# A change to a kernel

A Trainium2 kernel in Tile for eight cores. Each change is traced through the code before it is run; then its result is given, and at the end why.

## The inputs

From the reference program:

~~~python
kernel_name = 'mk_conv_preact_d2_conv_nchw256_r4_8675ad'
~~~

The reference program's inputs, by name, type and shape, before any split over the cores:

~~~text
x: bfloat16 [32, 64, 56, 56]
L0_conv_weight: bfloat16 [64, 64, 3, 3]
L0_conv_scale: bfloat16 [64]
L1_conv_v_reduce: bfloat16 [16, 64]
L1_conv_g_reduce: bfloat16 [16]
L1_conv_b_reduce: bfloat16 [16]
L1_conv_bn_gamma: bfloat16 [16]
L1_conv_bn_beta: bfloat16 [16]
L1_conv_bn_mean: bfloat16 [16]
L1_conv_bn_var: bfloat16 [16]
L1_conv_v_span: bfloat16 [784, 16]
L1_conv_g_span: bfloat16 [784]
L1_conv_b_span: bfloat16 [784]
~~~

## The kernel

This version passes the check below.

~~~python
import contextlib
import numpy as np
import ml_dtypes
from concourse import bass, mybir
from concourse.libnrt import PhysicalAddress, logical_to_physical_core_id, get_dma_mask_from_physical
BF = mybir.dt.bfloat16
F32 = mybir.dt.float32
AF = mybir.ActivationFunctionType
OP = mybir.AluOpType
E = mybir.EngineType
NP = 119
NQ = 117
NPC = 19
CHUNKS = [(0, 0, 1), (0, 1, 2), (0, 3, 3), (0, 6, 2), (1, 0, 3), (1, 3, 3), (1, 6, 1), (1, 7, 1)]
MAXR = 3
EPS = 1e-5
def input_shard_spec():
    return {"x": (("core_a", "core_b", "hbm"), None, None, None)}
def kernel(tc, ins, outs):
    nc = tc.nc
    out = outs[0]
    x = ins["x"]
    ident_d = nc.inline_tensor(np.eye(128, dtype=np.float32).astype(ml_dtypes.bfloat16), name="c_ident")
    pa = np.zeros((128, 128), np.float32)
    pb = np.zeros((128, 2, 128), np.float32)
    for i in range(128):
        for j in range(128):
            if i // 2 == j // 2:
                pa[i, j] = 0.5
            if (i % 64) // 2 == (j % 64) // 2:
                pb[i, j // 64, j] = 0.25
    pair_d = nc.inline_tensor(np.concatenate([pa, pb.reshape(128, 256)], axis=1), name="c_pair")
    e17 = np.zeros((17, NP), np.float32)
    mk = np.zeros((NP, 7), np.float32)
    for f in range(7):
        for j in range(17):
            e17[j, f * 17 + j] = 1.0
            mk[f * 17 + j, 6 - f] = 1.0
    e17_d = nc.inline_tensor(e17, name="c_e17")
    mk_d = nc.inline_tensor(mk, name="c_mask")
    Wp = nc.dram_tensor("wp_tab", [11, 16, 19 * 17], BF)
    Xd = [nc.dram_tensor(f"xpatch{P}", [3, 1241, 128], BF) for P in range(2)]
    recv = [nc.dram_tensor(f"recv{k}", [7, 128, 392 * n], BF) for k, (P, r0, n) in enumerate(CHUNKS)]
    with contextlib.ExitStack() as st:
        cpool = st.enter_context(tc.tile_pool(name="const", bufs=1))
        xpool = st.enter_context(tc.tile_pool(name="xp", bufs=1))
        wk = st.enter_context(tc.tile_pool(name="wk", bufs=2))
        xtp = st.enter_context(tc.tile_pool(name="xt", bufs=2))
        up = st.enter_context(tc.tile_pool(name="u", bufs=3))
        pu = st.enter_context(tc.psum_pool(name="pu", bufs=3))
        po = st.enter_context(tc.psum_pool(name="po", bufs=2))
        xin = [xpool.tile([128, 56, 56], BF, name=f"xin{P}") for P in range(2)]
        for P in range(2):
            for h in range(2):
                nc.sync.dma_start(out=xin[P][:, 28 * h:28 * h + 28, :].rearrange("p h w -> p (h w)"),
                                  in_=x[2 * P:2 * P + 2, :, 28 * h:28 * h + 28, :].rearrange("b c h w -> (b c) (h w)"))
        pair = cpool.tile([128, 384], F32, name="pair")
        nc.scalar.dma_start(out=pair[:, :128], in_=pair_d[:, :128])
        cw = cpool.tile([64, 64, 9], BF, name="cw")
        nc.scalar.dma_start(out=cw[:], in_=ins["L0_conv_weight"][:].rearrange("o i kh kw -> o i (kh kw)"))
        csc = cpool.tile([64, 1], BF, name="csc")
        nc.scalar.dma_start(out=csc[:], in_=ins["L0_conv_scale"][:].rearrange("(p o) -> p o", o=1))
        ident = cpool.tile([128, 128], BF, name="ident")
        nc.scalar.dma_start(out=ident[:], in_=ident_d[:])
        epst = cpool.tile([128, 2], F32, name="epst")
        nc.vector.memset(epst[:, 0:1], EPS)
        nc.scalar.activation(out=epst[:, 1:2], in_=epst[:, 0:1], func=AF.Sqrt)
        vs = cpool.tile([112, 7, 16], BF, name="vs")
        nc.sync.dma_start(out=vs[:], in_=ins["L1_conv_v_span"][:].rearrange("(ki q) j -> q ki j", ki=7))
        gs = cpool.tile([112, 7], BF, name="gs")
        nc.sync.dma_start(out=gs[:], in_=ins["L1_conv_g_span"][:].rearrange("(ki q) -> q ki", ki=7), allow_slow_non_contiguous=True)
        bs = cpool.tile([112, 7], BF, name="bs")
        nc.sync.dma_start(out=bs[:], in_=ins["L1_conv_b_span"][:].rearrange("(ki q) -> q ki", ki=7), allow_slow_non_contiguous=True)
        vr = cpool.tile([16, 64], BF, name="vr")
        nc.sync.dma_start(out=vr[:], in_=ins["L1_conv_v_reduce"][:])
        sm = cpool.tile([16, 6], BF, name="sm")
        for i, n in enumerate(("g_reduce", "b_reduce", "bn_gamma", "bn_beta", "bn_mean", "bn_var")):
            nc.sync.dma_start(out=sm[:, i:i + 1], in_=ins["L1_conv_" + n][:].rearrange("(p o) -> p o", o=1))
        e17t = cpool.tile([17, NP], F32, name="e17t")
        nc.sync.dma_start(out=e17t[:], in_=e17_d[:])
        mask = cpool.tile([NP, 7], F32, name="mask")
        nc.sync.dma_start(out=mask[:], in_=mk_d[:])
        nc.sync.dma_start(out=pair[:, 128:], in_=pair_d[:, 128:])
        xs = [[xpool.tile([128, 30, 58], BF, name=f"xs{P}{h}") for h in range(2)] for P in range(2)]
        x1n = [xpool.tile([128, 56, 60], BF, name=f"x1n{P}") for P in range(2)]
        x1 = [xpool.tile([128, 56, 56], BF, name=f"x1_{P}") for P in range(2)]
        for P in range(2):
            for h in range(2):
                nc.gpsimd.memset(xs[P][h][:, 29 * h:29 * h + 1, :], 0.0)
                nc.gpsimd.memset(xs[P][h][:, :, 0:58:57], 0.0)
        zt = cpool.tile([128, 384], BF, name="zt")
        nc.gpsimd.memset(zt[:], 0.0)
        for P in range(2):
            nc.gpsimd.memset(x1n[P][:, :, 56:60], 0.0)
        zv = zt[:].rearrange("p (w c) -> p w c", w=3)
        nc.gpsimd.dma_start(out=Wp[0:2].rearrange("k g f -> (k g) f"), in_=zt[:32, :323])
        nc.gpsimd.dma_start(out=Wp[9:11].rearrange("k g f -> (k g) f"), in_=zt[:32, :323])
        for P in range(2):
            nc.gpsimd.dma_start(out=Xd[P][:, 0:61, :].rearrange("w r c -> r w c"), in_=zv[:61])
            nc.gpsimd.dma_start(out=Xd[P][:, 1181:1241, :].rearrange("w r c -> r w c"), in_=zv[:60])
        sgw = cpool.tile([64, 9, 2, 64], BF, name="sgw")
        dsc = cpool.tile([64, 64], BF, name="dsc")
        wc = cpool.tile([128, 9, 64], BF, name="wc")
        def conv_weights():
            for h in range(2):
                nc.scalar.activation(out=sgw[:, :, h, :], in_=cw[:].rearrange("o i k -> o k i"), func=AF.Sign)
            nc.vector.tensor_tensor(out=dsc[:], in0=ident[:64, :64], in1=csc[:, 0:1].to_broadcast([64, 64]), op=OP.mult)
            ptw = pu.tile([128, 2, 512], F32, name="pu_t")
            for k in range(9):
                nc.tensor.matmul(ptw[:, k // 8, (k % 8) * 64:(k % 8) * 64 + 64], lhsT=sgw[:, k, :, :].rearrange("o h i -> o (h i)"),
                                 rhs=dsc[:], start=True, stop=True)
            nc.vector.tensor_copy(out=wc[:].rearrange("p k o -> p (k o)"), in_=ptw[:].rearrange("p a b -> p (a b)")[:, :576])
        R = {}
        load = [0.0, 0.0]
        sums = [cpool.tile([128, 2], F32, name=f"sums{P}") for P in range(2)]
        negm = [cpool.tile([128, 1], F32, name=f"negm{P}") for P in range(2)]
        def mean(P):
            for h in range(2):
                nc.vector.tensor_scalar(out=x1[P][:, 28 * h:28 * h + 28, :], in0=xin[P][:, 28 * h:28 * h + 28, :], scalar1=1.0, scalar2=0.0,
                                        op0=OP.mult, op1=OP.add, accum_out=sums[P][:, h:h + 1])
            pm = po.tile([128, 512], F32, name="po_t")
            for h in range(2):
                nc.tensor.matmul(pm[:, :1], lhsT=pair[:, 0:128], rhs=sums[P][:, h:h + 1], start=(h == 0), stop=(h == 1))
            nc.vector.tensor_scalar(out=negm[P][:], in0=pm[:, :1], scalar1=-1.0 / 3136.0, scalar2=None, op0=OP.mult)
        def sign(P, h):
            for (o0, o1, r0) in (((1, 29, 0), (29, 30, 28)) if h == 0 else ((0, 29, 27),)):
                nc.scalar.activation(out=xs[P][h][:, o0:o1, 1:57], in_=xin[P][:, r0:r0 + o1 - o0, :], func=AF.Sign,
                                     bias=negm[P][:, :1], scale=1.0)
        stats = {}
        def conv(P, c):
            if c == 0:
                stats[P] = wk.tile([128, 2, 4, 6], F32, name="stats")
            h, l0 = c // 2, 14 * (c % 2)
            pc = pu.tile([128, 2, 512], F32, name="pu_t")
            for k in range(10):
                for b in range(2):
                    for s_ in range(2):
                        if k < 9:
                            kh, kw = k // 3, k % 3
                            lhsT = wc[64 * b:64 * b + 64, k, :]
                            rhs = xs[P][h][64 * b:64 * b + 64, l0 + 7 * s_ + kh:l0 + 7 * s_ + kh + 7, kw:kw + 56]
                        else:
                            lhsT = ident[64 * b:64 * b + 64, 64 * b:64 * b + 64]
                            rhs = xin[P][64 * b:64 * b + 64, 14 * c + 7 * s_:14 * c + 7 * s_ + 7, :]
                        nc.tensor.matmul(pc[64 * s_:64 * s_ + 64, b, :392], lhsT=lhsT, rhs=rhs, start=(k == 0), stop=(k == 9))
                yield
            for b in range(2):
                for s_ in range(2):
                    nc.scalar.copy(out=x1[P][64 * b:64 * b + 64, 14 * c + 7 * s_:14 * c + 7 * s_ + 7, :].rearrange("p h w -> p (h w)"),
                                   in_=pc[64 * s_:64 * s_ + 64, b, :392])
                nc.vector.bn_stats(out=stats[P][:, b, c, :], in_=pc[:, b, :392])
        def normalize(P):
            mv = wk.tile([128, 2, 2], F32, name="mv")
            for b in range(2):
                nc.vector.bn_aggr(out=mv[:, b, :], in_=stats[P][:, b].rearrange("p a b -> p (a b)"))
            msq = wk.tile([128, 2], F32, name="msq")
            nc.vector.tensor_tensor(out=msq[:], in0=mv[:, :, 0], in1=mv[:, :, 0], op=OP.mult)
            nc.vector.tensor_tensor(out=mv[:, :, 1], in0=mv[:, :, 1], in1=msq[:], op=OP.add)
            yield
            pm = po.tile([128, 512], F32, name="po_t")
            for b in range(2):
                nc.tensor.matmul(pm[:, :2], lhsT=pair[:, 128 + 128 * b:256 + 128 * b], rhs=mv[:, b, :], start=(b == 0), stop=(b == 1))
            g = wk.tile([128, 5], F32, name="g5")
            nc.vector.tensor_copy(out=g[:, 0:2], in_=pm[:, :2])
            nc.vector.scalar_tensor_tensor(out=g[:, 2:3], in0=g[:, 0:1], scalar=g[:, 0:1], in1=g[:, 1:2], op0=OP.mult, op1=OP.subtract)
            yield
            nc.scalar.activation(out=g[:, 2:3], in_=g[:, 2:3], func=AF.Sqrt, scale=-1.0, bias=epst[:, 0:1])
            yield
            nc.vector.reciprocal(out=g[:, 3:4], in_=g[:, 2:3])
            nc.vector.scalar_tensor_tensor(out=g[:, 4:5], in0=g[:, 0:1], scalar=-1.0, in1=g[:, 3:4], op0=OP.mult, op1=OP.mult)
            for h in range(2):
                (nc.vector if P == 0 else nc.gpsimd).tensor_scalar(out=x1n[P][:, 28 * h:28 * h + 28, 0:56], in0=x1[P][:, 28 * h:28 * h + 28, :],
                                        scalar1=g[:, 3:4], scalar2=g[:, 4:5], op0=OP.mult, op1=OP.add)
            yield
        def transposes(P, h):
            xf = x1n[P][:].rearrange("p h w -> p (h w)")
            pt2 = pu.tile([128, 2, 8, 128], BF, name="pu_t")
            pt1 = po.tile([128, 8, 128], BF, name="po_t")
            xts = wk.tile([112, 3, 5, 128], BF, name="xts")
            for b in range(3):
                pt = pt2[:, b] if b < 2 else pt1[:]
                for k in range(5):
                    o = 1680 * h + 3 * k + b
                    nc.tensor.transpose(pt[:112, k, :], xf[:, o:min(o + 15 * 112, 3360):15], ident[:])
                src = pt[:112, :5, :].rearrange("p k c -> p (k c)")
                dst = xts[:, b].rearrange("p k c -> p (k c)")
                yield
                nc.vector.tensor_copy(out=dst, in_=src)
                load[1] += 400
                nc.sync.dma_start(out=Xd[P][b, 61 + 560 * h:621 + 560 * h, :].rearrange("(p k) c -> p (k c)", k=5), in_=dst)
        def rmaps(P):
            pr = pu.tile([128, 2, 512], F32, name="pu_t")
            xr = x1n[P][:].rearrange("p (r f) (a t) -> p f t r a", f=7, t=3)
            for tt in range(3):
                for f in range(7):
                    for b in range(2):
                        nc.tensor.matmul(pr[:NP, b, 152 * tt:152 * tt + 152].rearrange("p (r a) -> p r a", a=NPC),
                                         lhsT=WR[64 * b:64 * b + 64, 17 * f:17 * f + NP],
                                         rhs=xr[64 * b:64 * b + 64, f, 2 - tt, :, 0:NPC], start=(f == 0), stop=(f == 6),
                                         skip_group_check=True)
                    if f % 4 == 3:
                        yield
                yield
            r = wk.tile([NP, 2, 456], BF, name="r", bufs=1)
            nc.scalar.activation(out=r[:], in_=pr[:NP, :, :456], func=AF.Relu, bias=stv[:, 1:2], scale=stv[:, 0:1])
            R[P] = xpool.tile([NP, 7, 2, 3, 152], BF, name=f"R{P}")
            eng = nc.vector if P == 0 else nc.gpsimd
            load[0] += 811
            for n in range(7):
                eng.tensor_scalar(out=R[P][:, n].rearrange("p b t m -> p (b t m)"), in0=r[:].rearrange("p b m -> p (b m)"),
                                  scalar1=mask[:, n:n + 1], scalar2=None, op0=OP.mult)
        U = {}
        def load_xt(k):
            P, r0, nr = CHUNKS[k]
            xt = xtp.tile([NQ, MAXR, NPC, 128], BF, name="xt")
            s = Xd[P][0:1, 0, :]
            for rr in range(nr):
                for p in range(3):
                    srcap = bass.AP(tensor=s.tensor, offset=p * 1241 * 128 + 7 * (r0 + rr) * 20 * 128,
                                    ap=[[20 * 128, 13], [128, 3], [1, NPC * 128]])
                    nc.sync.dma_start(out=xt[39 * p:39 * p + 39, rr].rearrange("p n c -> p (n c)"), in_=srcap)
            return xt
        def ugen(k, tt, xt):
            nr = CHUNKS[k][2]
            u = up.tile([NP, MAXR * NPC, 128], BF, name="U")
            U[(k, tt)] = u
            m = nr * NPC * 2
            xv = xt[:, :nr].rearrange("p r n (b c) -> p (r n b) c", b=2)
            uv = u[:, :nr * NPC].rearrange("p n (b c) -> p (n b) c", b=2)
            for gp in range(8):
                ps = pu.tile([128, 2, 512], F32, name="pu_t")
                for gi in range(2):
                    g = 2 * gp + gi
                    nc.tensor.matmul(ps[:NP, gi, :4 * m].rearrange("p (n d) -> p n d", d=4), lhsT=T[:, tt, g, :],
                                     rhs=xv[:, :, 4 * g:4 * g + 4], start=True, stop=True)
                dst = uv[:, :, 8 * gp:8 * gp + 8].rearrange("p m (g d) -> p g m d", g=2)
                src = ps[:NP, :, :4 * m].rearrange("p g (m d) -> p g m d", d=4)
                ca, cd = 8 * m * 0.833 + 51, 8 * m * 1.04 + 65
                if load[0] + ca <= load[1] + cd:
                    nc.scalar.copy(out=dst, in_=src)
                    load[0] += ca
                else:
                    nc.vector.tensor_copy(out=dst, in_=src)
                    load[1] += cd
                yield
        def reduce(k, tt):
            P, r0, nr = CHUNKS[k]
            u = U.pop((k, tt))
            t = 2 - tt
            wn = NPC if 3 * (NPC - 1) + t < 56 else NPC - 1
            for rr in range(nr):
                ps = po.tile([128, 512], F32, name="po_t")
                for n in range(wn):
                    nc.tensor.matmul(ps[:, 14 * n:14 * n + 14].rearrange("p (b f) -> p b f", b=2), lhsT=u[:, rr * NPC + n, :],
                                     rhs=R[P][:, :, :, tt, (r0 + rr) * NPC + n].rearrange("p f b -> p b f"), start=True, stop=True,
                                     skip_group_check=True)
                    if n % 7 == 6:
                        yield
                for b in range(2):
                    src = ps[64 * b:64 * b + 64, :14 * wn].rearrange("p (w b f) -> p b f w", b=2, f=7)[:, b]
                    dst = x1[P][64 * b:64 * b + 64, 7 * (r0 + rr):7 * (r0 + rr) + 7, t:56:3]
                    nc.vector.tensor_tensor(out=dst, in0=src, in1=dst, op=OP.add)
                    load[1] += 133 * 1.04 + 65
                yield
        def drive(*gens, side=None):
            gens = [g for g in gens if g is not None]
            while gens:
                for g in list(gens):
                    try:
                        next(g)
                    except StopIteration:
                        gens.remove(g)
                if side is not None:
                    next(side, None)
        def steps(g, n):
            for _ in range(n):
                next(g, None)
        def reduce_weights():
            sq = cpool.tile([16, 64], F32, name="sq")
            ssr = cpool.tile([16, 1], F32, name="ssr")
            nc.vector.tensor_tensor(out=sq[:], in0=vr[:], in1=vr[:], op=OP.mult)
            nc.vector.tensor_reduce(out=ssr[:], in_=sq[:], axis=mybir.AxisListType.X, op=OP.add)
            nc.scalar.activation(out=ssr[:], in_=ssr[:], func=AF.Sqrt)
            nc.vector.reciprocal(out=ssr[:], in_=ssr[:])
            nc.vector.tensor_tensor(out=ssr[:], in0=ssr[:], in1=sm[:, 0:1], op=OP.mult)
            wrd = cpool.tile([16, 2, 64], BF, name="wrd")
            for h in range(2):
                nc.vector.tensor_scalar(out=wrd[:, h, :], in0=vr[:], scalar1=ssr[:, :1], scalar2=None, op0=OP.mult)
            pw = po.tile([128, 512], F32, name="po_t")
            nc.tensor.matmul(pw[:, :16], lhsT=wrd[:].rearrange("j h c -> j (h c)"), rhs=ident[:16, :16], start=True, stop=True)
            WR = cpool.tile([128, 221], BF, name="WR")
            nc.gpsimd.memset(WR[:], 0.0)
            nc.vector.tensor_copy(out=WR[:, 102:118], in_=pw[:, :16])
            st17 = cpool.tile([17, 2], F32, name="st17")
            nc.gpsimd.memset(st17[:, 0:1], 0.0)
            nc.gpsimd.memset(st17[:, 1:2], 1.0)
            tmp16 = cpool.tile([16, 2], F32, name="tmp16")
            nc.scalar.activation(out=tmp16[:, 0:1], in_=sm[:, 5:6], func=AF.Sqrt, bias=epst[:16, 0:1])
            nc.vector.reciprocal(out=tmp16[:, 0:1], in_=tmp16[:, 0:1])
            nc.vector.tensor_tensor(out=st17[:16, 0:1], in0=tmp16[:, 0:1], in1=sm[:, 2:3], op=OP.mult)
            nc.vector.tensor_tensor(out=tmp16[:, 1:2], in0=sm[:, 1:2], in1=sm[:, 4:5], op=OP.subtract)
            nc.vector.tensor_tensor(out=tmp16[:, 1:2], in0=tmp16[:, 1:2], in1=st17[:16, 0:1], op=OP.mult)
            nc.vector.tensor_tensor(out=st17[:16, 1:2], in0=tmp16[:, 1:2], in1=sm[:, 3:4], op=OP.add)
            pst = po.tile([128, 512], F32, name="po_t")
            nc.tensor.matmul(pst[:NP, :2], lhsT=e17t[:], rhs=st17[:], start=True, stop=True)
            stv = cpool.tile([NP, 2], F32, name="stv")
            nc.vector.tensor_copy(out=stv[:], in_=pst[:NP, :2])
            return WR, stv
        def span_weights():
            sqs = cpool.tile([112, 7, 16], F32, name="sqs")
            ss = cpool.tile([112, 7], F32, name="ss")
            nc.vector.tensor_tensor(out=sqs[:], in0=vs[:], in1=vs[:], op=OP.mult)
            nc.vector.tensor_reduce(out=ss[:], in_=sqs[:], axis=mybir.AxisListType.X, op=OP.add)
            nc.scalar.activation(out=ss[:], in_=ss[:], func=AF.Sqrt)
            nc.vector.reciprocal(out=ss[:], in_=ss[:])
            nc.vector.tensor_tensor(out=ss[:], in0=ss[:], in1=gs[:], op=OP.mult)
            Wt = cpool.tile([112, 19, 17], BF, name="Wt")
            nc.gpsimd.memset(Wt[:], 0.0)
            nc.vector.tensor_tensor(out=Wt[:, 6:13, 0:16], in0=vs[:], in1=ss[:].unsqueeze(2).to_broadcast([112, 7, 16]), op=OP.mult)
            nc.vector.tensor_copy(out=Wt[:, 6:13, 16], in_=bs[:])
            nc.sync.dma_start(out=Wp[2:9].rearrange("k g f -> (k g) f"), in_=Wt[:].rearrange("p e j -> p (e j)"))
            T = cpool.tile([NQ, 3, 16, NP], BF, name="T")
            for qw in range(9):
                a, p = qw // 3, qw % 3
                src = Wp[0:1, :, 0:NP]
                srcap = bass.AP(tensor=src.tensor, offset=qw * 16 * 323, ap=[[17, 13], [323, 48], [1, NP]])
                nc.sync.dma_start(out=T[39 * p + a:39 * p + 39:3, :, :, :].rearrange("q t g f -> q (t g) f"), in_=srcap)
            return T
        ms = tc.manual_schedule(engines={E.PE, E.Activation, E.DVE, E.SP})
        ms.__enter__()
        mean(0)
        conv_weights()
        sign(0, 0)
        mean(1)
        sign(0, 1)
        sign(1, 0)
        T = span_weights()
        drive(conv(0, 0))
        sign(1, 1)
        drive(conv(0, 1))
        WR, stv = reduce_weights()
        drive(conv(0, 2))
        drive(conv(0, 3))
        cv = [conv(1, c) for c in range(4)]
        nm = normalize(0)
        next(nm)
        steps(cv[0], 5)
        next(nm)
        next(nm)
        steps(cv[0], 4)
        drive(nm)
        tr = transposes(0, 0)
        drive(tr)
        drive(cv[0])
        drive(transposes(0, 1))
        xts_ = {0: load_xt(0)}
        drive(cv[1])
        drive(rmaps(0))
        xts_[1] = load_xt(1)
        drive(cv[2])
        drive(cv[3])
        def side():
            yield from normalize(1)
            for _ in range(24):
                yield
            for h in range(2):
                yield from transposes(1, h)
            yield from rmaps(1)
        sd = side()
        with tc.collective(replica_groups=[list(range(8))], shared_outs=[r_[:] for r_ in recv], sems=len(CHUNKS)) as cc:
            def send(k):
                P, r0, nr = CHUNKS[k]
                src = x1[P][:, 7 * r0:7 * (r0 + nr), :].rearrange("p h w -> p (h w)")
                for arm in tc.SwitchCoreId([E.Pool, E.SP], n=256):
                    rank = arm.logical % 8
                    base = arm.logical - rank
                    dst_p = logical_to_physical_core_id(base, arm.node_id_4)
                    pa_ = PhysicalAddress.from_phys(dst_p, node_id=arm.node_id_4)
                    if rank == 0:
                        if k == 0:
                            cc.wait_entry_barrier(synchronizes=[r_[:] for r_ in recv])
                        nc.sync.dma_start(out=out[2 * P:2 * P + 2, :, 7 * r0:7 * (r0 + nr), :].rearrange("b c h w -> (b c) (h w)"), in_=src)
                        inc = 0
                        for r in range(1, 8):
                            sp = logical_to_physical_core_id(base + r, arm.node_id_4)
                            inc += bin(get_dma_mask_from_physical(sp, dst_p)).count("1")
                        for j in ([k - 1] if k else []) + ([k] if k == len(CHUNKS) - 1 else []):
                            Pj, rj, nj = CHUNKS[j]
                            cc.wait_inc(cc.sems[j], inc, acquire=[recv[j][:]])
                            dstap = bass.AP(tensor=out[0:1, 0:1, 0:1, 0:1].tensor, offset=(4 + 2 * Pj) * 64 * 3136 + 7 * rj * 56,
                                            ap=[[3136, 128], [4 * 64 * 3136, 7], [1, 392 * nj]])
                            nc.sync.dma_start(out=dstap, in_=recv[j][:].rearrange("r p f -> p r f"))
                    else:
                        cc.remote_dma(recv[k][rank - 1], src, remote_sem=cc.sems[k], pid=pa_.pnc, routing_id=pa_.rid,
                                      dma_engine_mask=get_dma_mask_from_physical(int(arm) % 128, dst_p))
            prev = None
            for k in range(len(CHUNKS)):
                if k + 1 < len(CHUNKS) and k + 1 not in xts_:
                    xts_[k + 1] = load_xt(k + 1)
                for tt in range(3):
                    drive(ugen(k, tt, xts_[k]), reduce(*prev) if prev else None, side=sd)
                    if prev and prev[1] == 2:
                        send(prev[0])
                    prev = (k, tt)
            drive(reduce(*prev))
            send(prev[0])
        ms.__exit__(None, None, None)
~~~

## The check

Each version is built for the chip and then run in the instruction-level simulator with its race detector on. The run must end, and the outputs must be finite and agree with the reference within bounds. A version can fail by a data race, a semaphore race, a deadlock, NaN or inf, wrong values, a read of memory that it has not written, or a refusal by the build. The simulator fills memory that was never written with NaN and refuses most reads of bytes that still belong to an earlier tile. Tile gives a tile its slot at its first write; tiles of one tag take their slots in the order in which the code first writes them, while other ready work may be reordered; a deadlock over slots is found when the kernel is built.

## Change 1, to the kernel above

~~~diff
--- before.py
+++ after.py
@@ -47,25 +47,39 @@
         wk = st.enter_context(tc.tile_pool(name="wk", bufs=2))
         xtp = st.enter_context(tc.tile_pool(name="xt", bufs=2))
         up = st.enter_context(tc.tile_pool(name="u", bufs=3))
-        pu = st.enter_context(tc.psum_pool(name="pu", bufs=3))
-        po = st.enter_context(tc.psum_pool(name="po", bufs=2))
+        ps8 = st.enter_context(tc.psum_pool(name="ps8", bufs=1))
+        rot = [0, 0]
+        def banks2():
+            j = (rot[0] + 1) // 2 % 3
+            rot[0] = 2 * ((rot[0] + 1) // 2) + 2
+            return ps8.tile([128, 2, 512], F32, name=f"pair{j}", offset=4096 * j)
+        def bank_of6(dt=F32):
+            j = rot[0] % 6
+            rot[0] += 1
+            return ps8.tile([128, 2048 // mybir.dt.size(dt)], dt, name=f"one{j}_{mybir.dt.size(dt)}", offset=2048 * j)
+        def bank_small():
+            j = 6 + rot[1] % 2
+            rot[1] += 1
+            return ps8.tile([128, 512], F32, name=f"small{j}", offset=2048 * j)
         xin = [xpool.tile([128, 56, 56], BF, name=f"xin{P}") for P in range(2)]
-        for P in range(2):
+        def load_x(P):
             for h in range(2):
                 nc.sync.dma_start(out=xin[P][:, 28 * h:28 * h + 28, :].rearrange("p h w -> p (h w)"),
                                   in_=x[2 * P:2 * P + 2, :, 28 * h:28 * h + 28, :].rearrange("b c h w -> (b c) (h w)"))
-        pair = cpool.tile([128, 384], F32, name="pair")
-        nc.scalar.dma_start(out=pair[:, :128], in_=pair_d[:, :128])
-        cw = cpool.tile([64, 64, 9], BF, name="cw")
-        nc.scalar.dma_start(out=cw[:], in_=ins["L0_conv_weight"][:].rearrange("o i kh kw -> o i (kh kw)"))
+        load_x(0)
         csc = cpool.tile([64, 1], BF, name="csc")
         nc.scalar.dma_start(out=csc[:], in_=ins["L0_conv_scale"][:].rearrange("(p o) -> p o", o=1))
         ident = cpool.tile([128, 128], BF, name="ident")
         nc.scalar.dma_start(out=ident[:], in_=ident_d[:])
+        cw = cpool.tile([64, 64, 9], BF, name="cw")
+        nc.scalar.dma_start(out=cw[:], in_=ins["L0_conv_weight"][:].rearrange("o i kh kw -> o i (kh kw)"))
+        pair = cpool.tile([128, 384], F32, name="pair")
+        nc.scalar.dma_start(out=pair[:, :128], in_=pair_d[:, :128])
         epst = cpool.tile([128, 2], F32, name="epst")
         nc.vector.memset(epst[:, 0:1], EPS)
         nc.scalar.activation(out=epst[:, 1:2], in_=epst[:, 0:1], func=AF.Sqrt)
         vs = cpool.tile([112, 7, 16], BF, name="vs")
+        load_x(1)
         nc.sync.dma_start(out=vs[:], in_=ins["L1_conv_v_span"][:].rearrange("(ki q) j -> q ki j", ki=7))
         gs = cpool.tile([112, 7], BF, name="gs")
         nc.sync.dma_start(out=gs[:], in_=ins["L1_conv_g_span"][:].rearrange("(ki q) -> q ki", ki=7), allow_slow_non_contiguous=True)
@@ -82,7 +96,8 @@
         nc.sync.dma_start(out=mask[:], in_=mk_d[:])
         nc.sync.dma_start(out=pair[:, 128:], in_=pair_d[:, 128:])
         xs = [[xpool.tile([128, 30, 58], BF, name=f"xs{P}{h}") for h in range(2)] for P in range(2)]
-        x1n = [xpool.tile([128, 56, 60], BF, name=f"x1n{P}") for P in range(2)]
+        x1f = [xpool.tile([128, 3600], BF, name=f"x1n{P}") for P in range(2)]
+        x1n = [t[:, :3360].rearrange("p (h w) -> p h w", w=60) for t in x1f]
         x1 = [xpool.tile([128, 56, 56], BF, name=f"x1_{P}") for P in range(2)]
         for P in range(2):
             for h in range(2):
@@ -92,6 +107,7 @@
         nc.gpsimd.memset(zt[:], 0.0)
         for P in range(2):
             nc.gpsimd.memset(x1n[P][:, :, 56:60], 0.0)
+            nc.gpsimd.memset(x1f[P][:, 3360:], 0.0)
         zv = zt[:].rearrange("p (w c) -> p w c", w=3)
         nc.gpsimd.dma_start(out=Wp[0:2].rearrange("k g f -> (k g) f"), in_=zt[:32, :323])
         nc.gpsimd.dma_start(out=Wp[9:11].rearrange("k g f -> (k g) f"), in_=zt[:32, :323])
@@ -101,11 +117,12 @@
         sgw = cpool.tile([64, 9, 2, 64], BF, name="sgw")
         dsc = cpool.tile([64, 64], BF, name="dsc")
         wc = cpool.tile([128, 9, 64], BF, name="wc")
-        def conv_weights():
+        def conv_weights_a():
             for h in range(2):
                 nc.scalar.activation(out=sgw[:, :, h, :], in_=cw[:].rearrange("o i k -> o k i"), func=AF.Sign)
             nc.vector.tensor_tensor(out=dsc[:], in0=ident[:64, :64], in1=csc[:, 0:1].to_broadcast([64, 64]), op=OP.mult)
-            ptw = pu.tile([128, 2, 512], F32, name="pu_t")
+        def conv_weights_b():
+            ptw = banks2()
             for k in range(9):
                 nc.tensor.matmul(ptw[:, k // 8, (k % 8) * 64:(k % 8) * 64 + 64], lhsT=sgw[:, k, :, :].rearrange("o h i -> o (h i)"),
                                  rhs=dsc[:], start=True, stop=True)
@@ -118,7 +135,8 @@
             for h in range(2):
                 nc.vector.tensor_scalar(out=x1[P][:, 28 * h:28 * h + 28, :], in0=xin[P][:, 28 * h:28 * h + 28, :], scalar1=1.0, scalar2=0.0,
                                         op0=OP.mult, op1=OP.add, accum_out=sums[P][:, h:h + 1])
-            pm = po.tile([128, 512], F32, name="po_t")
+        def mean_pair(P):
+            pm = bank_small()
             for h in range(2):
                 nc.tensor.matmul(pm[:, :1], lhsT=pair[:, 0:128], rhs=sums[P][:, h:h + 1], start=(h == 0), stop=(h == 1))
             nc.vector.tensor_scalar(out=negm[P][:], in0=pm[:, :1], scalar1=-1.0 / 3136.0, scalar2=None, op0=OP.mult)
@@ -131,7 +149,7 @@
             if c == 0:
                 stats[P] = wk.tile([128, 2, 4, 6], F32, name="stats")
             h, l0 = c // 2, 14 * (c % 2)
-            pc = pu.tile([128, 2, 512], F32, name="pu_t")
+            pc = [bank_of6() for _ in range(2)]
             for k in range(10):
                 for b in range(2):
                     for s_ in range(2):
@@ -142,13 +160,17 @@
                         else:
                             lhsT = ident[64 * b:64 * b + 64, 64 * b:64 * b + 64]
                             rhs = xin[P][64 * b:64 * b + 64, 14 * c + 7 * s_:14 * c + 7 * s_ + 7, :]
-                        nc.tensor.matmul(pc[64 * s_:64 * s_ + 64, b, :392], lhsT=lhsT, rhs=rhs, start=(k == 0), stop=(k == 9))
+                        nc.tensor.matmul(pc[b][64 * s_:64 * s_ + 64, :392], lhsT=lhsT, rhs=rhs, start=(k == 0), stop=(k == 9))
                 yield
             for b in range(2):
                 for s_ in range(2):
-                    nc.scalar.copy(out=x1[P][64 * b:64 * b + 64, 14 * c + 7 * s_:14 * c + 7 * s_ + 7, :].rearrange("p h w -> p (h w)"),
-                                   in_=pc[64 * s_:64 * s_ + 64, b, :392])
-                nc.vector.bn_stats(out=stats[P][:, b, c, :], in_=pc[:, b, :392])
+                    dst = x1[P][64 * b:64 * b + 64, 14 * c + 7 * s_:14 * c + 7 * s_ + 7, :].rearrange("p h w -> p (h w)")
+                    src = pc[b][64 * s_:64 * s_ + 64, :392]
+                    if b == 1 and s_ == 1:
+                        nc.vector.tensor_copy(out=dst, in_=src)
+                    else:
+                        nc.scalar.copy(out=dst, in_=src)
+                nc.vector.bn_stats(out=stats[P][:, b, c, :], in_=pc[b][:, :392])
         def normalize(P):
             mv = wk.tile([128, 2, 2], F32, name="mv")
             for b in range(2):
@@ -157,7 +179,7 @@
             nc.vector.tensor_tensor(out=msq[:], in0=mv[:, :, 0], in1=mv[:, :, 0], op=OP.mult)
             nc.vector.tensor_tensor(out=mv[:, :, 1], in0=mv[:, :, 1], in1=msq[:], op=OP.add)
             yield
-            pm = po.tile([128, 512], F32, name="po_t")
+            pm = bank_small()
             for b in range(2):
                 nc.tensor.matmul(pm[:, :2], lhsT=pair[:, 128 + 128 * b:256 + 128 * b], rhs=mv[:, b, :], start=(b == 0), stop=(b == 1))
             g = wk.tile([128, 5], F32, name="g5")
@@ -173,15 +195,12 @@
                                         scalar1=g[:, 3:4], scalar2=g[:, 4:5], op0=OP.mult, op1=OP.add)
             yield
         def transposes(P, h):
-            xf = x1n[P][:].rearrange("p h w -> p (h w)")
-            pt2 = pu.tile([128, 2, 8, 128], BF, name="pu_t")
-            pt1 = po.tile([128, 8, 128], BF, name="po_t")
             xts = wk.tile([112, 3, 5, 128], BF, name="xts")
             for b in range(3):
-                pt = pt2[:, b] if b < 2 else pt1[:]
+                pt = bank_of6(BF)[:].rearrange("p (k c) -> p k c", c=128)
                 for k in range(5):
                     o = 1680 * h + 3 * k + b
-                    nc.tensor.transpose(pt[:112, k, :], xf[:, o:min(o + 15 * 112, 3360):15], ident[:])
+                    nc.tensor.transpose(pt[:, k, :], x1f[P][:, o:o + 15 * 127 + 1:15], ident[:])
                 src = pt[:112, :5, :].rearrange("p k c -> p (k c)")
                 dst = xts[:, b].rearrange("p k c -> p (k c)")
                 yield
@@ -189,20 +208,19 @@
                 load[1] += 400
                 nc.sync.dma_start(out=Xd[P][b, 61 + 560 * h:621 + 560 * h, :].rearrange("(p k) c -> p (k c)", k=5), in_=dst)
         def rmaps(P):
-            pr = pu.tile([128, 2, 512], F32, name="pu_t")
-            xr = x1n[P][:].rearrange("p (r f) (a t) -> p f t r a", f=7, t=3)
+            pr = [bank_of6() for _ in range(2)]
+            xr = x1n[P].rearrange("p (r f) (a t) -> p f t r a", f=7, t=3)
             for tt in range(3):
                 for f in range(7):
                     for b in range(2):
-                        nc.tensor.matmul(pr[:NP, b, 152 * tt:152 * tt + 152].rearrange("p (r a) -> p r a", a=NPC),
-                                         lhsT=WR[64 * b:64 * b + 64, 17 * f:17 * f + NP],
+                        nc.tensor.matmul(pr[b][:, 152 * tt:152 * tt + 152].rearrange("p (r a) -> p r a", a=NPC),
+                                         lhsT=WR[64 * b:64 * b + 64, 17 * f:17 * f + 128],
                                          rhs=xr[64 * b:64 * b + 64, f, 2 - tt, :, 0:NPC], start=(f == 0), stop=(f == 6),
                                          skip_group_check=True)
-                    if f % 4 == 3:
-                        yield
-                yield
+            yield
             r = wk.tile([NP, 2, 456], BF, name="r", bufs=1)
-            nc.scalar.activation(out=r[:], in_=pr[:NP, :, :456], func=AF.Relu, bias=stv[:, 1:2], scale=stv[:, 0:1])
+            for b in range(2):
+                nc.scalar.activation(out=r[:, b], in_=pr[b][:NP, :456], func=AF.Relu, bias=stv[:, 1:2], scale=stv[:, 0:1])
             R[P] = xpool.tile([NP, 7, 2, 3, 152], BF, name=f"R{P}")
             eng = nc.vector if P == 0 else nc.gpsimd
             load[0] += 811
@@ -228,10 +246,10 @@
             xv = xt[:, :nr].rearrange("p r n (b c) -> p (r n b) c", b=2)
             uv = u[:, :nr * NPC].rearrange("p n (b c) -> p (n b) c", b=2)
             for gp in range(8):
-                ps = pu.tile([128, 2, 512], F32, name="pu_t")
+                ps = banks2()
                 for gi in range(2):
                     g = 2 * gp + gi
-                    nc.tensor.matmul(ps[:NP, gi, :4 * m].rearrange("p (n d) -> p n d", d=4), lhsT=T[:, tt, g, :],
+                    nc.tensor.matmul(ps[:, gi, :4 * m].rearrange("p (n d) -> p n d", d=4), lhsT=T[:, tt, g, :],
                                      rhs=xv[:, :, 4 * g:4 * g + 4], start=True, stop=True)
                 dst = uv[:, :, 8 * gp:8 * gp + 8].rearrange("p m (g d) -> p g m d", g=2)
                 src = ps[:NP, :, :4 * m].rearrange("p g (m d) -> p g m d", d=4)
@@ -249,7 +267,7 @@
             t = 2 - tt
             wn = NPC if 3 * (NPC - 1) + t < 56 else NPC - 1
             for rr in range(nr):
-                ps = po.tile([128, 512], F32, name="po_t")
+                ps = bank_small()
                 for n in range(wn):
                     nc.tensor.matmul(ps[:, 14 * n:14 * n + 14].rearrange("p (b f) -> p b f", b=2), lhsT=u[:, rr * NPC + n, :],
                                      rhs=R[P][:, :, :, tt, (r0 + rr) * NPC + n].rearrange("p f b -> p b f"), start=True, stop=True,
@@ -275,71 +293,75 @@
         def steps(g, n):
             for _ in range(n):
                 next(g, None)
-        def reduce_weights():
-            sq = cpool.tile([16, 64], F32, name="sq")
-            ssr = cpool.tile([16, 1], F32, name="ssr")
+        sq = cpool.tile([16, 64], F32, name="sq")
+        ssr = cpool.tile([16, 1], F32, name="ssr")
+        sqs = cpool.tile([112, 7, 16], F32, name="sqs")
+        ss = cpool.tile([112, 7], F32, name="ss")
+        tmp16 = cpool.tile([16, 2], F32, name="tmp16")
+        st17 = cpool.tile([17, 2], F32, name="st17")
+        nc.gpsimd.memset(st17[:, 0:1], 0.0)
+        nc.gpsimd.memset(st17[:, 1:2], 1.0)
+        wrd = cpool.tile([16, 2, 64], BF, name="wrd")
+        WR = cpool.tile([128, 230], BF, name="WR")
+        nc.gpsimd.memset(WR[:], 0.0)
+        stv = cpool.tile([NP, 2], F32, name="stv")
+        Wt = cpool.tile([112, 19, 17], BF, name="Wt")
+        nc.gpsimd.memset(Wt[:], 0.0)
+        T = cpool.tile([NQ, 3, 16, 128], BF, name="T")
+        nc.gpsimd.memset(T[:, :, :, NP:], 0.0)
+        def weights_a():
+            nc.vector.tensor_tensor(out=sqs[:], in0=vs[:], in1=vs[:], op=OP.mult)
+            nc.vector.tensor_reduce(out=ss[:], in_=sqs[:], axis=mybir.AxisListType.X, op=OP.add)
             nc.vector.tensor_tensor(out=sq[:], in0=vr[:], in1=vr[:], op=OP.mult)
             nc.vector.tensor_reduce(out=ssr[:], in_=sq[:], axis=mybir.AxisListType.X, op=OP.add)
+            nc.scalar.activation(out=ss[:], in_=ss[:], func=AF.Sqrt)
             nc.scalar.activation(out=ssr[:], in_=ssr[:], func=AF.Sqrt)
+            nc.scalar.activation(out=tmp16[:, 0:1], in_=sm[:, 5:6], func=AF.Sqrt, bias=epst[:16, 0:1])
+        def weights_b():
+            nc.vector.reciprocal(out=ss[:], in_=ss[:])
+            nc.vector.tensor_tensor(out=ss[:], in0=ss[:], in1=gs[:], op=OP.mult)
+            nc.vector.tensor_tensor(out=Wt[:, 6:13, 0:16], in0=vs[:], in1=ss[:].unsqueeze(2).to_broadcast([112, 7, 16]), op=OP.mult)
+            nc.vector.tensor_copy(out=Wt[:, 6:13, 16], in_=bs[:])
+            nc.sync.dma_start(out=Wp[2:9].rearrange("k g f -> (k g) f"), in_=Wt[:].rearrange("p e j -> p (e j)"))
+            for qw in range(9):
+                a, p = qw // 3, qw % 3
+                src = Wp[0:1, :, 0:NP]
+                srcap = bass.AP(tensor=src.tensor, offset=qw * 16 * 323, ap=[[17, 13], [323, 48], [1, NP]])
+                nc.sync.dma_start(out=T[39 * p + a:39 * p + 39:3, :, :, :NP].rearrange("q t g f -> q (t g) f"), in_=srcap)
             nc.vector.reciprocal(out=ssr[:], in_=ssr[:])
             nc.vector.tensor_tensor(out=ssr[:], in0=ssr[:], in1=sm[:, 0:1], op=OP.mult)
-            wrd = cpool.tile([16, 2, 64], BF, name="wrd")
             for h in range(2):
                 nc.vector.tensor_scalar(out=wrd[:, h, :], in0=vr[:], scalar1=ssr[:, :1], scalar2=None, op0=OP.mult)
-            pw = po.tile([128, 512], F32, name="po_t")
-            nc.tensor.matmul(pw[:, :16], lhsT=wrd[:].rearrange("j h c -> j (h c)"), rhs=ident[:16, :16], start=True, stop=True)
-            WR = cpool.tile([128, 221], BF, name="WR")
-            nc.gpsimd.memset(WR[:], 0.0)
-            nc.vector.tensor_copy(out=WR[:, 102:118], in_=pw[:, :16])
-            st17 = cpool.tile([17, 2], F32, name="st17")
-            nc.gpsimd.memset(st17[:, 0:1], 0.0)
-            nc.gpsimd.memset(st17[:, 1:2], 1.0)
-            tmp16 = cpool.tile([16, 2], F32, name="tmp16")
-            nc.scalar.activation(out=tmp16[:, 0:1], in_=sm[:, 5:6], func=AF.Sqrt, bias=epst[:16, 0:1])
             nc.vector.reciprocal(out=tmp16[:, 0:1], in_=tmp16[:, 0:1])
             nc.vector.tensor_tensor(out=st17[:16, 0:1], in0=tmp16[:, 0:1], in1=sm[:, 2:3], op=OP.mult)
             nc.vector.tensor_tensor(out=tmp16[:, 1:2], in0=sm[:, 1:2], in1=sm[:, 4:5], op=OP.subtract)
             nc.vector.tensor_tensor(out=tmp16[:, 1:2], in0=tmp16[:, 1:2], in1=st17[:16, 0:1], op=OP.mult)
             nc.vector.tensor_tensor(out=st17[:16, 1:2], in0=tmp16[:, 1:2], in1=sm[:, 3:4], op=OP.add)
-            pst = po.tile([128, 512], F32, name="po_t")
+        def weights_c():
+            pw = bank_small()
+            nc.tensor.matmul(pw[:, :16], lhsT=wrd[:].rearrange("j h c -> j (h c)"), rhs=ident[:16, :16], start=True, stop=True)
+            nc.vector.tensor_copy(out=WR[:, 102:118], in_=pw[:, :16])
+            pst = bank_small()
             nc.tensor.matmul(pst[:NP, :2], lhsT=e17t[:], rhs=st17[:], start=True, stop=True)
-            stv = cpool.tile([NP, 2], F32, name="stv")
             nc.vector.tensor_copy(out=stv[:], in_=pst[:NP, :2])
-            return WR, stv
-        def span_weights():
-            sqs = cpool.tile([112, 7, 16], F32, name="sqs")
-            ss = cpool.tile([112, 7], F32, name="ss")
-            nc.vector.tensor_tensor(out=sqs[:], in0=vs[:], in1=vs[:], op=OP.mult)
-            nc.vector.tensor_reduce(out=ss[:], in_=sqs[:], axis=mybir.AxisListType.X, op=OP.add)
-            nc.scalar.activation(out=ss[:], in_=ss[:], func=AF.Sqrt)
-            nc.vector.reciprocal(out=ss[:], in_=ss[:])
-            nc.vector.tensor_tensor(out=ss[:], in0=ss[:], in1=gs[:], op=OP.mult)
-            Wt = cpool.tile([112, 19, 17], BF, name="Wt")
-            nc.gpsimd.memset(Wt[:], 0.0)
-            nc.vector.tensor_tensor(out=Wt[:, 6:13, 0:16], in0=vs[:], in1=ss[:].unsqueeze(2).to_broadcast([112, 7, 16]), op=OP.mult)
-            nc.vector.tensor_copy(out=Wt[:, 6:13, 16], in_=bs[:])
-            nc.sync.dma_start(out=Wp[2:9].rearrange("k g f -> (k g) f"), in_=Wt[:].rearrange("p e j -> p (e j)"))
-            T = cpool.tile([NQ, 3, 16, NP], BF, name="T")
-            for qw in range(9):
-                a, p = qw // 3, qw % 3
-                src = Wp[0:1, :, 0:NP]
-                srcap = bass.AP(tensor=src.tensor, offset=qw * 16 * 323, ap=[[17, 13], [323, 48], [1, NP]])
-                nc.sync.dma_start(out=T[39 * p + a:39 * p + 39:3, :, :, :].rearrange("q t g f -> q (t g) f"), in_=srcap)
-            return T
         ms = tc.manual_schedule(engines={E.PE, E.Activation, E.DVE, E.SP})
         ms.__enter__()
         mean(0)
-        conv_weights()
+        conv_weights_a()
+        mean_pair(0)
+        conv_weights_b()
         sign(0, 0)
+        sign(0, 1)
         mean(1)
-        sign(0, 1)
+        weights_a()
+        drive(conv(0, 0))
+        mean_pair(1)
+        weights_b()
         sign(1, 0)
-        T = span_weights()
-        drive(conv(0, 0))
+        drive(conv(0, 1))
         sign(1, 1)
-        drive(conv(0, 1))
-        WR, stv = reduce_weights()
         drive(conv(0, 2))
+        weights_c()
         drive(conv(0, 3))
         cv = [conv(1, c) for c in range(4)]
         nm = normalize(0)
@@ -349,8 +371,7 @@
         next(nm)
         steps(cv[0], 4)
         drive(nm)
-        tr = transposes(0, 0)
-        drive(tr)
+        drive(transposes(0, 0))
         drive(cv[0])
         drive(transposes(0, 1))
         xts_ = {0: load_xt(0)}
~~~

### Trace

1. The hunks, in order.
   - Pools: `pu` (3 slots of two banks) and `po` (2 slots of one) become `ps8`, `bufs=1`. Its tiles are placed by `offset`: `banks2` (4096·j, j 0–2), `bank_of6` (2048·j, j 0–5, F32 or BF), `bank_small` (banks 6, 7).
   - Loads: `load_x(1)` moves after the Sqrt warm-up; `csc`, `ident`, `cw`, `pair` are reordered.
   - `x1n` becomes a view of `x1f` [128, 3600], whose tail is memset.
   - `conv_weights` and `mean` are split in two.
   - `conv` takes two one-bank tiles, and one of its four copies goes to VectorE.
   - `normalize` takes a small bank. `transposes` widens from 112 to 128 columns, one bank per `b`.
   - `rmaps` widens to 128 output rows, and its activation is split by `b`.
   - `ugen` writes 128 rows; `reduce` takes small banks.
   - Weight tiles are hoisted, `WR` grows to 230 columns, `T` to 128; the weight code becomes `weights_a/b/c` and calls are reordered.

2. PSUM geometry. Pairs cover bytes 0–12287, small banks 12288–16383: exactly 16 KiB. A BF tile has `2048 // 2` = 1024 elements, viewed as k=8, c=128, which is one bank. A pair starts at an even bank, so `ps[:, gi, :4 * m]`, at most 4·114 = 456 fp32, stays in one bank.

3. Does the rotation hand out a bank whose holder is still unfinished? Run `rot[0]`.
   - `conv_weights_b`: j=0, banks 0,1, rot 2.
   - conv(0,0): 2,3. conv(0,1): 4,5. conv(0,2): 0,1. conv(0,3): 2,3, rot 10.
   - `steps(cv[0], 5)`: banks 4,5, rot 12, left half accumulated.
   - `transposes(0, 0)`: banks 0,1,2, rot 15. Banks 4,5 are untouched, and a transpose clears bits only in its own bank.
   - `drive(cv[0])` finishes and evacuates 4,5. `transposes(0, 1)`: 3,4,5, rot 18.
   - cv[1]: 0,1. rmaps(0): 2,3. cv[2]: 4,5. cv[3]: 0,1, rot 26.
   No holder is reached early here.

4. Main loop, where `ugen` and the side generator interleave. A `ugen` trip takes a pair, writes it and copies it before its yield, so it holds nothing across rounds. `transposes(1, h)` holds one bank over one round: at rot 26 it takes bank 2 (rot 27). `ugen` then computes j = 28//2 % 3 = 2, banks 4,5, rot 30. The held bank's copy comes next, and only then bank 0 is taken. With `rmaps(1)` starting at an odd value such as 29, banks 5 and 0 are taken (rot 31); `ugen` gets j = 16 % 3 = 1, banks 2,3. The rounding-up never returns a held bank.

5. Small banks. mean_pair(0) 6, mean_pair(1) 7, weights_c 6 and 7, normalize(0) 6, normalize(1) 7. `normalize` copies `pm` to `g` in the same step as its matmuls. `reduce` holds a bank across yields, but normalize(1) finishes in the first `drive`, when `prev` is None. Consecutive `reduce` tiles alternate, and each is evacuated before the next is taken. No slot cycle.

6. Different names now cover the same bytes (`pair2`, `one4_4`, `one4_2`). Could reuse go unordered? Each reuse follows the last reader in program order, per steps 3–5, and the four manual engines keep that order. The ordering between engines rests on Tile tracking accesses by address for tiles placed with `offset`; the printed lines do not show that machinery. The Trainium skill's PSUM page says the chip does not arbitrate bank conflicts, so this is the largest exposure. Nothing printed contradicts the tracking.

7. Wider transposes. Index `o:o + 15 * 127 + 1:15`, largest o = 1680 + 12 + 2 = 1694, end 1694 + 1906 = 3600, the exact row length. For h=0 the largest element is 14 + 1905 = 1919. Columns 0–55 of each row are written by `normalize`, 56–59 by memset, 3360–3599 by the new memset. All bytes have a writer earlier in the code. Output [128,128] per k; `pt[:112, :5, :]` reads only written cells.

8. Wider `rmaps`. f=6: 102 + 128 = 230 columns, exact. Rows 119–127 take columns 17f+119 and up, which the WR memset zeroed (data sits at 102:118). `pr[b][:NP, :456]` reads 3·152 = 456 written columns. `start=(f == 0)` of a later `tt` clears bits only, after the earlier group in that bank is done. The two row tiles (b) still write separate banks, which avoids the row-tile collision.

9. Wider `T`. The memset writes `T[:, :, :, NP:]`; nine DMAs write `:NP`, rows 39p+a step 3, 13 rows each, so all 117 rows. `(t g)` merges with step 128. The three source dims match 13, 48, 119. All 128 columns of lhsT are written; output rows 119–127 are zero and never copied.

10. `conv` evacuation: for b=1, s_=1 VectorE reads PSUM partitions 64–127 and writes SBUF 64–127 in bf16, with one PSUM input. That is legal. `nc.scalar.copy` and `bn_stats` touch the same bank; same-tile tracking serialises them, as for the old ScalarE/VectorE pair on that tile.

11. Reordered calls: any read before its writer? `mean_pair(0)` precedes `sign(0, 0)` and `sign(0, 1)`; `mean_pair(1)` precedes `sign(1, 0)`. `conv_weights_b` precedes conv(0,0). `weights_a` makes `ss`, `ssr`, `tmp16` before `weights_b`; `wrd`, `st17` come before `weights_c`; `weights_c` precedes `rmaps(0)`. `WR`, `stv`, `T` are now outer names seen by the closures. `mean(1)` scribbles x1[1] before conv(1,·) overwrites it. Every wait points backwards in program order, so the in-order queues form no cycle.

12. Side timing: normalize(1), 24 idle yields and six transpose yields need about 35 rounds. `load_xt(4)` is traced at k=3, after nine drives of at least 8 rounds, 72. `R[1]` exists before k=4 by the same count. Xd[1] is written first.

13. SBUF growth is 2·480 for `x1f`, 864 for `T`, 18 for `WR`; the large tiles total about 190 KiB against roughly 208 KiB usable, so there is room.

14. Weighing. No read lacks a writer, no index passes its end, no bank is handed out while held. The riskiest new access is the first write through a pair or single-bank tile over bytes last read under another name; program order after the evacuating copy closes it, given address tracking. The forecast is a pass, with the remaining doubt on overlapping `offset` tiles.

Verdict before the run: it passes the check (chance of passing: 80 in 100).

### Result

The version passed the check.

## Why change 1 passed

A near version deadlocked:

~~~text
concourse.bass_interp.DeadlockException: Deadlock detected!
Tile pair0_992 (needed by I-993, InstMatmult from kernel.py::254) is waiting for a slot of tag 'offset=0 bytes=4096 bufs=1 align_bytes=32' of pool 'ps8' (bufs=1); live tiles on the bytes of that tag's free slots: one0_2_986.
If tiles on the same bytes must be live at the same time, give one of them other bytes, for example with offset= or a larger ring window.
Core 0, ins I-994, InstMatmult from kernel.py::254 deadlocked waiting for instruction I-993, InstMatmult from kernel.py::254 to start in instruction I-994
[cut]
~~~

From that version to this one:

~~~diff
--- before.py
+++ after.py
@@ -49,16 +49,16 @@
         up = st.enter_context(tc.tile_pool(name="u", bufs=3))
         ps8 = st.enter_context(tc.psum_pool(name="ps8", bufs=1))
-        rot = [0, 0, 0]
+        rot = [0, 0]
         def banks2():
-            j = rot[0] % 3
-            rot[0] += 1
+            j = (rot[0] + 1) // 2 % 3
+            rot[0] = 2 * ((rot[0] + 1) // 2) + 2
             return ps8.tile([128, 2, 512], F32, name=f"pair{j}", offset=4096 * j)
         def bank_of6(dt=F32):
-            j = rot[1] % 6
-            rot[1] += 1
+            j = rot[0] % 6
+            rot[0] += 1
             return ps8.tile([128, 2048 // mybir.dt.size(dt)], dt, name=f"one{j}_{mybir.dt.size(dt)}", offset=2048 * j)
         def bank_small():
-            j = 6 + rot[2] % 2
-            rot[2] += 1
+            j = 6 + rot[1] % 2
+            rot[1] += 1
             return ps8.tile([128, 512], F32, name=f"small{j}", offset=2048 * j)
         xin = [xpool.tile([128, 56, 56], BF, name=f"xin{P}") for P in range(2)]
@@ -218,7 +218,5 @@
                                          rhs=xr[64 * b:64 * b + 64, f, 2 - tt, :, 0:NPC], start=(f == 0), stop=(f == 6),
                                          skip_group_check=True)
-                    if f % 4 == 3:
-                        yield
-                yield
+            yield
             r = wk.tile([NP, 2, 456], BF, name="r", bufs=1)
             for b in range(2):
~~~

The riskiest place is the side generator inside `drive`. `transposes` yields after writing its bank and copies it only on resumption, while `ugen` takes a pair between. In-order engines make a pair on that bank wait for a copy queued later.

The near version counted pairs and singles apart. On entering the main loop it had taken one pair and 24 singles. `normalize(1)` (four yields) and 24 idle yields put `transposes(1, 0)` in round 29, in the fourth drive, after 26 `ugen` pairs. Its single is 24 % 6 = 0, `one0_2`; the next pair is 27 % 3 = 0, `pair0`. That matches the message: `pair0_992` waits on bytes whose live tile is `one0_2_986`.

Here one counter serves both. Round 29 has `rot[0]` 78: bank 0, then 79. `j = (rot[0] + 1) // 2 % 3` gives pair 1, and `rot[0] = 2 * ((rot[0] + 1) // 2) + 2` gives 82, so bank 4 follows. The pair always begins past the held bank.

Hunk 2 cuts `rmaps` from six yields to one. Six could let `ugen` go round its three pairs into the banks held; that half alone is not run.

The deciding rule, waiting for a slot with live bytes, comes from the message; the order comes from the code.

On a chip. No chip run of this version is shown, and a pass in the simulator leaves that open.

The trace in hindsight. The forecast was right. Step 4 decided it: it found the hold across the yield and showed that the rounding passes it. Its start for `transposes(1, h)`, "at rot 26 it takes bank 2", is false: 26 is the count on entering the main loop, and `transposes(1, 0)` begins at 78, on bank 0; the argument holds there too. Its odd start for `rmaps(1)` does not arise: by count that begins in round 35 at 102, on banks 0 and 1, and the next round is a ninth one that takes no pair.

Step 13 is false: "the large tiles total about 190 KiB". Adding `xin`, `x1`, `x1f`, `xs`, `xt`, `U`, `T`, `R`, `xts` and the smaller weights gives about 180 KiB; the conclusion stands.

Step 6 rested on unseen address tracking. Tile supplies the order: the first writes of overlapping `offset` tiles stay in program order, each waiting for the last use of the tiles written earlier on its bytes.

To carry over. When PSUM tiles of two sizes are placed over the same banks by `offset`, replay the counters through interleaved generators and check that no tile is taken on a bank whose evacuating copy comes after a later yield.
